# A change to a kernel

A Trainium2 kernel in raw Bass. Each change is traced through the code before it is run; then its result is given, and at the end why.

## The inputs

From the reference program:

~~~python
kernel_name = 'mk_adaln_d1_jaxref_r8_fc2da2'
_drawn_inputs = setup_inputs
def setup_inputs(seed: int=0):
    np.random.seed(seed)
    _w = jnp.asarray
    def _L0_attn_setup():
        import math
        import jax, jax.numpy as jnp
        import numpy as np
        N_HEADS = 16
        LOCAL_HEADS = 8
        GLOBAL_HEADS = N_HEADS - LOCAL_HEADS
        WINDOW = 32
        NEG_INF = -1e+30
        key = jax.random.key(seed)
        ks = jax.random.split(key, 6)
        B, S, E = (1, 512, 128)
        inp = {'hidden_states': jax.random.normal(ks[0], (B, S, E), dtype=jnp.float32), 'Wq': jax.random.normal(ks[1], (E, E), dtype=jnp.float32) * (1.0 / math.sqrt(E)), 'Wk': jax.random.normal(ks[2], (E, E), dtype=jnp.float32) * (1.0 / math.sqrt(E)), 'Wv': jax.random.normal(ks[3], (E, E), dtype=jnp.float32) * (1.0 / math.sqrt(E)), 'Wo': jax.random.normal(ks[4], (E, E), dtype=jnp.float32) * (1.0 / math.sqrt(E)), 'bo': jnp.zeros((E,), dtype=jnp.float32)}
        return inp
    _L0_attn_in = _L0_attn_setup()
    def _L0_ffn_setup():
        import jax, jax.numpy as jnp
        import numpy as np
        E = 16
        H = 128
        F = 256
        TOP_K = 1
        B, S = (2, 128)
        key = jax.random.key(seed)
        ks = jax.random.split(key, 7)
        s = 0.02
        return {'hidden_states': jax.random.normal(ks[0], (B, S, H), jnp.float32), 'w_router': jax.random.normal(ks[1], (E, H), jnp.float32) * s, 'gate_up_proj': jax.random.normal(ks[2], (E, H, 2 * F), jnp.float32) * s, 'down_proj': jax.random.normal(ks[3], (E, F, H), jnp.float32) * s, 'w_gate': jax.random.normal(ks[4], (F, H), jnp.float32) * s, 'w_up': jax.random.normal(ks[5], (F, H), jnp.float32) * s, 'w_down': jax.random.normal(ks[6], (H, F), jnp.float32) * s}
    _L0_ffn_in = _L0_ffn_setup()
    _L0_c = _w((lambda *s: np.random.randn(*s).astype(np.float32) * 0.05)(4, 128))
    _L0_wmod = _w((lambda *s: np.random.randn(*s).astype(np.float32) * 0.05)(128, 6 * 128) * 128 ** (-0.5))
    _d = {'L0_attn_hidden_states': _L0_attn_in['hidden_states'], 'L0_attn_Wq': _L0_attn_in['Wq'], 'L0_attn_Wk': _L0_attn_in['Wk'], 'L0_attn_Wv': _L0_attn_in['Wv'], 'L0_attn_Wo': _L0_attn_in['Wo'], 'L0_attn_bo': _L0_attn_in['bo'], 'L0_ffn_w_router': _L0_ffn_in['w_router'], 'L0_ffn_gate_up_proj': _L0_ffn_in['gate_up_proj'], 'L0_ffn_down_proj': _L0_ffn_in['down_proj'], 'L0_ffn_w_gate': _L0_ffn_in['w_gate'], 'L0_ffn_w_up': _L0_ffn_in['w_up'], 'L0_ffn_w_down': _L0_ffn_in['w_down'], 'L0_c': _L0_c, 'L0_wmod': _L0_wmod}
    _x0 = _d['L0_attn_hidden_states']
    _d['L0_attn_hidden_states'] = jax.random.normal(jax.random.fold_in(jax.random.key(seed), 1), (4, 1024, 128), dtype=_x0.dtype)
    del _x0
    return _d
def setup_inputs(seed=0):
    import zlib
    import numpy as np
    out = dict(_drawn_inputs(seed))
    spreads = {'L0_attn_bo': (0.0, 0.324)}
    factors = {'L0_ffn_w_router': 8.0,
     'L0_ffn_gate_up_proj': 8.0,
     'L0_ffn_down_proj': 8.0,
     'L0_ffn_w_gate': 8.0,
     'L0_ffn_w_up': 8.0,
     'L0_ffn_w_down': 8.0}
    for name, (base, spread) in spreads.items():
        noise = np.random.default_rng([zlib.crc32(name.encode()), seed]).standard_normal(out[name].shape)
        drawn = base * np.exp(spread * noise) if base else spread * noise
        out[name] = jnp.asarray(drawn.astype(out[name].dtype))
    for name, factor in factors.items():
        out[name] = (out[name] * factor).astype(out[name].dtype)
    return out
~~~

## The kernel

This version passes the check below. Parts that the changes do not touch are left out, as marked.

~~~python
from contextlib import ExitStack
import concourse.bass as bass
from concourse import mybir
F32 = mybir.dt.float32
BF16 = mybir.dt.bfloat16
I32 = mybir.dt.int32
ALU = mybir.AluOpType
ACT = mybir.ActivationFunctionType
AX = mybir.AxisListType
P = 128
B, S, E = 4, 1024, 128
TPB = S // P
NT = B * TPB
# ... lines 14 to 17 left out
NE, F = 16, 256
# ... lines 19 to 27 left out
WE = 2 * F + 2 * E
REGION = B * S + P
RW = E + 1
ONES = 1 + 0x3F80 / 2 ** 23
HALF = 512
def adaln_kernel(nc, x, wqT, wkT, wvT, woT, bo, wrT, gate_up, down, wgT, wuT, wdT, cT, wmod, out):
    ctx = ExitStack()
    with ctx:
# ... lines 36 to 43 left out
        x_sb = sb("x_sb", [P, NT, E])
# ... lines 45 to 51 left out
        mod_rows = sb("mod_rows", [P, B, 4, E])
        attn_sb = sb("attn_sb", [P, NT, E])
        dense_w = dict(wo=sb("wo", [P, E]), wr=sb("wr", [P, NE]), wg=sb("wg", [P, F]), wu=sb("wu", [P, F]),
                       wd=sb("wd", [P, 2, E]), wo_gated=sb("wo_gated", [P, B, E]),
                       wd_gated=sb("wd_gated", [P, B, 2, E]), blank=sb("blank", [P, 2 * NE, RW]))
        bo_sb = sb("bo_sb", [P, E])
        work = sb("work", [P, 31000])
        sorted_d = nc.dram_tensor("sorted_d", [NE * REGION + NE * P, RW], F32, kind="Internal").ap()
        expert_d = nc.dram_tensor("expert_d", [(NT + 2 * NE) * P, E], F32, kind="Internal").ap()
        s_setup_stored = setup(nc, sem, psum, work, x, x_sb, wqT, wkT, wvT, bo, bo_sb, cT, wmod, ident, identb, mask_qk, mask_kq,
              mask_lq, mask_lk, mod_cols, mod_rows, q_parts_d, k_parts_d, v_d)
        attention(nc, sem, psum, work, attn_sb, ident, identb, mask_qk, mask_kq, mask_lq, mask_lk, q_parts_d,
                  k_parts_d, v_d, s_setup_stored, x_sb, bo_sb, mod_rows, dense_w, woT, wrT, wgT, wuT, wdT, sorted_d)
        feed_forward(nc, sem, psum, work, x_sb, attn_sb, ident, mod_cols, mod_rows, dense_w, gate_up, down,
# ... lines 66 to 70 left out
def setup(nc, sem, psum, work, x, x_sb, wqT, wkT, wvT, bo, bo_sb, cT, wmod, ident, identb, mask_qk, mask_kq,
          mask_lq, mask_lk, mod_cols, mod_rows, q_parts_d, k_parts_d, v_d):
# ... lines 73 to 79 left out
    wq_sb, wk_sb, wv_sb = part(E), part(E), part(E)
    wmod_sb = part(6 * E)
# ... lines 82 to 88 left out
    xn = part(TPB * E).rearrange("p (t e) -> p t e", t=TPB)
# ... lines 90 to 118 left out
    with nc.Block() as block:
        @block.sync
        def _(sp):
# ... lines 122 to 124 left out
            sp.dma_start(x_sb[:, 0:TPB, :], xv[0]).then_inc(s_x0, 16)
            sp.dma_start(c_sb, cT).then_inc(s_wm, 16)
            sp.dma_start(wmod_sb, wmod).then_inc(s_wm, 16)
            for b in range(1, B):
                sp.dma_start(x_sb[:, b * TPB:(b + 1) * TPB, :], xv[b]).then_inc(s_x, 16)
            with sp.Fori(0, B) as b:
                cols = bass.ds(b * S, S)
# ... lines 132 to 136 left out
                sp.dma_start(v_d[bass.ds(b, 1)].rearrange("o p n -> (o p) n"),
# ... lines 138 to 192 left out
        def _(act):
# ... lines 194 to 232 left out
            for b in range(B):
                act.wait_ge(s_rows, b + 1)
                act.activation(mod_rows[:, b], psum[:, b % 2, :].rearrange("p (j e) -> p j e", j=4),
                               ACT.Copy).then_inc(s_rowsb, 1)
        @block.vector
        def _(dve):
            dve.sem_inc(s_rest, 4)
            set_ones(dve, 1)
            def statistics(b):
                for t in range(TPB):
                    dve.bn_stats(stats[:, t, :], x_sb[:, bass.ds(b * TPB + t, 1), :].rearrange("p o e -> p (o e)"))\
# ... lines 244 to 249 left out
                dve.tensor_scalar(ve, mv[:, :, 1], EPS, None, ALU.add).then_inc(s_ve, 1)
            def norm(b):
# ... lines 252 to 254 left out
                for t in range(TPB):
                    n = dve.tensor_scalar(xn[:, t, :], x_sb[:, bass.ds(b * TPB + t, 1), :].rearrange("p o e -> p (o e)"),
                                          mv[:, t, 0:1], rstd[:, t:t + 1], ALU.subtract, ALU.mult)
                n.then_inc(s_xn, 1)
            def copy_mod(b):
                dve.tensor_copy(mod_b, mod_cols[:, 0:2, bass.ds(b, 1)].rearrange("p j o -> p (j o)")).then_inc(s_modb, 1)
# ... lines 261 to 263 left out
            dve.tensor_scalar(c_exp, c_exp, 1.0, None, ALU.add).then_inc(s_c, 1)
# ... lines 265 to 267 left out
            dve.tensor_tensor(c_silu, c_exp, c_sb, ALU.mult).then_inc(s_c, 1)
            dve.wait_ge(s_c, 3)
            dve.tensor_copy(c_bc, c_silu.unsqueeze(2).broadcast_to([P, B, P])).then_inc(s_c, 1)
# ... lines 271 to 273 left out
            for j in (1, 3):
                dve.tensor_scalar(mod_cols[:, j, :], mod_cols[:, j, :], 1.0, None, ALU.add).then_inc(s_mod, 1)
# ... lines 276 to 280 left out
            def step(b):
                def rest_of(n, w, cols):
# ... lines 283 to 285 left out
                    dve.scalar_tensor_tensor(out=rest[:, w, cols], in0=psum[:, 2 + n, :],
                                             scalar=SCALE if w == 0 else 1.0, in1=q_parts[:, w, 0, cols],
                                             op0=ALU.mult, op1=ALU.subtract).then_inc(s_rest, 1)
# ... lines 289 to 306 left out
            dve.tensor_scalar(mod_rows[:, :, 2, :], mod_rows[:, :, 2, :], 1.0, None, ALU.add).then_inc(s_mod, 1)
        @block.tensor
        def _(pe):
            pe.wait_ge(s_wm, 32)
            pe.wait_ge(s_c, 3)
            for n, j in enumerate((0, 1, 3, 4)):
                mm = pe.matmul(psum[:, 4, n * B:(n + 1) * B], wmod_sb[:, j * E:(j + 1) * E], c_silu, start=True, stop=True)
# ... lines 314 to 343 left out
            for b in range(B):
                if b > 1:
                    pe.wait_ge(s_rowsb, b - 1)
                pe.matmul(psum[:, b % 2, :], c_bc[:, b, :], wmod_sb[:, 2 * E:6 * E], start=True, stop=True).then_inc(s_rows, 1)
# ... lines 348 to 370 left out
def slot_steps(with_next):
    steps = []
    for kb in range(TPB):
        for part in range(4 if kb < 4 else 2):
            steps.append(("score_g", kb, part))
            if part == (2 if kb < 4 else 1) and kb:
                steps += [("weigh_g", kb - 1, half) for half in range(0 if kb <= 4 else 1, 2)]
# ... lines 378 to 410 left out
def attention(nc, sem, psum, work, attn_sb, ident, identb, mask_qk, mask_kq, mask_lq, mask_lk, q_parts_d,
              k_parts_d, v_d, s_setup_stored, x_sb, bo_sb, mod_rows, dense_w, woT, wrT, wgT, wuT, wdT, sorted_d):
# ... lines 413 to 432 left out
    sign = part(B * E).rearrange("p (b m) -> p b m", b=B)
    size = part(B * E).rearrange("p (b m) -> p b m", b=B)
    s_init = sem("attention_memory_set")
    s_gates = sem("gate_steps")
# ... lines 437 to 450 left out
    s_dense_w, s_dense_steps, s_blank = sem("dense_weights_in"), sem("dense_weights_gated"), sem("blank_rows_out")
# ... lines 452 to 469 left out
    with nc.Block() as block:
        @block.sync
        def _(sp):
            def load(b, u, quad):
                h0, to = 4 * (u + NU * quad), slice(4 * quad, 4 * quad + 4)
                cols = bass.ds(b * S, S)
                def parts(of, i0, i1):
                    return of[h0:h0 + 4, i0:i1, :, cols].rearrange("h i d s -> (i d) h s")
                for r in range(NPART):
                    row = r * NPART * D
                    sp.dma_start(q_rep[u][row:row + NPART * D, to, :], parts(q_parts_d, 0, NPART)).then_inc(s_load[u][quad], 16)
                    cut = row + (NPART - r) * D
                    sp.dma_start(k_rep[u][row:cut, to, :], parts(k_parts_d, r, NPART)).then_inc(s_load[u][quad], 16)
                    if r:
                        sp.dma_start(k_rep[u][cut:row + NPART * D, to, :], parts(k_parts_d, 0, r)).then_inc(s_load[u][quad], 16)
                vals = v_d[bass.ds(b, 1)].rearrange("o p (t h w) -> (o p) t h w", t=TPB, h=H)
                sp.dma_start(v_u[u][:, :, to, :], vals[:, :, h0:h0 + 4, :]).then_inc(s_load[u][quad], 16)
            def rows(u, quad, unit):
                sp.wait_ge(s_mrows[quad], unit + 1)
                for i in range(NPART):
                    sp.dma_start(q_rep[u][KS + i:KS + i + 1, 4 * quad:4 * quad + 4, :],
                                 m_rows[quad][i * 4 * TPB:(i + 1) * 4 * TPB, :]).then_inc(s_m[quad], 16)
            sp.sem_inc(s_m[L], 16)
            load(0, 0, G)
            load(0, 0, L)
            for s, value in s_setup_stored:
                sp.wait_ge(s, value)
            for name, w in (("wo", woT), ("wr", wrT), ("wg", wgT), ("wu", wuT)):
                sp.dma_start(dense_w[name][:, :], w).then_inc(s_dense_w, 16)
            sp.dma_start(dense_w["wd"][:, :, :], wdT.rearrange("(c p) e -> p c e", p=P)).then_inc(s_dense_w, 16)
            load(0, 1, G)
            rows(0, G, 0)
            load(0, 1, L)
            sp.wait_ge(s_zero, 3)
            sp.dma_start(sorted_d[NE * REGION:, :].rearrange("(r p) e -> p r e", p=P),
                         dense_w["blank"][:, NE:2 * NE, :]).then_inc(s_blank, 16)
            def slot(b, u, s, more):
                rows(u, L, s)
                if not isinstance(b, int):
                    sp.wait_ge(s_weigh, s * STEPS + TPB + 2)
                    load(b + 1, u, G)
                if more:
                    rows(1 - u, G, s + 1)
                if not isinstance(b, int):
                    sp.wait_ge(s_weigh, s * STEPS + STEPS + 2)
                    load(b + 1, u, L)
            over_slots(sp, slot)
            sp.wait_ge(s_blank, 16)
            for quad in (G, L):
                sp.wait_ge(s_m[quad], B * NU * ROWS + 16 * quad)
        @block.gpsimd
        def _(pool):
            def split(quad, unit):
                pool.wait_ge(s_max[quad], unit + 1)
                m = maxima[quad][:, :, 0:TPB]
                n = unit * 8 + quad * 4
                pool.tensor_tensor(m_parts[quad][:, 0], zero, m, ALU.subtract).then_inc(s_split, 1)
                pool.wait_ge(s_split, n + 1)
                pool.tensor_tensor(left[quad], m, m_parts[quad][:, 0], ALU.add).then_inc(s_split, 1)
                pool.wait_ge(s_split, n + 2)
                pool.tensor_tensor(m_parts[quad][:, 1], zero, left[quad], ALU.subtract).then_inc(s_split, 1)
                pool.wait_ge(s_split, n + 3)
                pool.tensor_tensor(left[quad], left[quad], m_parts[quad][:, 1], ALU.add).then_inc(s_split, 1)
                pool.wait_ge(s_split, n + 4)
                pool.tensor_tensor(m_parts[quad][:, 2], zero, left[quad], ALU.subtract).then_inc(s_mparts[quad], 1)
            pool.memset(zero, 0.0).then_inc(s_zero, 1)
            pool.memset(dense_w["blank"][:, :, 0:E], 0.0).then_inc(s_zero, 1)
            pool.iota(dense_w["blank"][:, :, E:E + 1].bitcast(I32), pattern=[[P, 2 * NE], [0, 1]], base=NT * P,
                      channel_multiplier=1).then_inc(s_zero, 1)
            pool.wait_ge(s_zero, 3)
            for j in (0, 3):
                g = mod_rows[:, :, j, :]
                for i, (out, a, b, op) in enumerate(((sign, g, 0.0, ALU.is_ge), (sign, sign, 2.0, ALU.mult),
                                                     (sign, sign, 1.0, ALU.subtract), (size, g, sign, ALU.mult),
                                                     (size, size, 0.25, ALU.max), (g, size, sign, ALU.mult))):
                    if isinstance(b, float):
                        pool.tensor_scalar(out, a, b, None, op).then_inc(s_gates, 1)
                    else:
                        pool.tensor_tensor(out, a, b, op).then_inc(s_gates, 1)
                    pool.wait_ge(s_gates, (0 if j == 0 else 6) + i + 1)
            for b in range(B):
                pool.tensor_tensor(size[:, b, :], mod_rows[:, b, 0, :], bo_sb[:, :], ALU.mult).then_inc(s_gates, 1)
            pool.wait_ge(s_gates, 12 + B)
            split(G, 0)
            split(L, 0)
            def slot(b, u, s, more):
                n = 0
                for step in slot_steps(more):
                    if step[0] == "score_g":
                        _, kb, i = step
                        heads = slice(i, i + 1) if kb < 4 else slice(2 * i, 2 * i + 2)
                        diagonal = probs[kb % 2][:, heads, 0:P]
                        pool.wait_ge(s_exp, s * SCORES + n + 3)
                        pool.sem_inc(s_seen, 1)
                        pool.affine_select(out=diagonal, in_=diagonal, compare_op=ALU.is_ge, fill=0.0, base=0,
                                           pattern=[[0, heads.stop - heads.start], [1, P]],
                                           channel_multiplier=-1).then_inc(s_masked, 1)
                        n += 1
                    elif step[0] == "score_l":
                        kt = step[1]
                        to = local_weights(kt)
                        done = s * STEPS + 2 * kt
                        pool.wait_ge(s_exp, s * SCORES + n + 3)
                        pool.sem_inc(s_seen, 1)
                        pool.affine_select(out=to[:, :, 0:P], in_=to[:, :, 0:P], compare_op=ALU.is_ge, fill=0.0, base=0,
                                           pattern=[[0, 4], [1, P]], channel_multiplier=-1).then_inc(s_banded, 1)
                        pool.wait_ge(s_banded, done + 1)
                        pool.sem_inc(s_seen, 1)
                        late = to[:, :, WINDOW:min(BAND, S - kt * P)]
                        pool.affine_select(out=late, in_=late, compare_op=ALU.is_ge, fill=0.0, base=0,
                                           pattern=[[0, 4], [-1, min(BAND, S - kt * P) - WINDOW]],
                                           channel_multiplier=1).then_inc(s_banded, 1)
                        n += 1
                    elif step == MAXIMA_G[-1]:
# ... lines 584 to 600 stand in the diff
            act.sem_inc(s_out_free, 1)
            def slot(b, u, s, more):
                n = r = turned = 0
                for step in slot_steps(more):
                    if step[0] in ("max_g", "max_l", "turn_m", "turn_o"):
                        r += 1
                        turned = r if step[0] == "turn_o" else turned
                    elif step[0] in ("score_g", "score_l"):
                        kt = step[1] + (TPB if step[0] == "score_l" else 0)
                        to = probs[kt % 2] if kt < TPB else local_weights(kt - TPB)
                        bank = 2 * (n % 2)
                        act.wait_ge(s_score, s * SCORES + n + 1)
                        first = step[0] == "score_l" or step[2] == 0
                        if first:
                            act.wait_ge(s_weigh, s * STEPS + (kt + 1 if kt < TPB else 2 if kt < TPB + EARLY else TPB))
                        if step[0] == "score_l":
                            w = min(BAND, S - step[1] * P)
                            dst = to[:, :, 0:w].rearrange("p (a c) q -> p a c q", a=2)
                            src = psum[:, bank:bank + 2, 0:2 * BAND].rearrange("p a (c q) -> p a c q", c=2)[:, :, :, 0:w]
                        elif step[1] < 4:
                            cols = S - step[1] * P
                            dst = to[:, step[2], 0:cols]
                            src = psum[:, bank:bank + 2, :].rearrange("p a q -> p (a q)")[:, 0:cols]
                        else:
                            cols = S - step[1] * P
                            dst = to[:, 2 * step[2]:2 * step[2] + 2, 0:cols]
                            src = psum[:, bank:bank + 2, 0:cols]
                        act.activation(dst, src, ACT.Exp).then_inc(s_exp, 1)
                        n += 1
                    elif step[0] == "out":
                        act.wait_ge(s_weigh, s * STEPS + (step[1] + 1) * TPB + 2)
                        act.wait_ge(s_ring, RING_A + s * RING + turned)
                        act.activation(o_sb, psum[:, 6:8, :].rearrange("p a q -> p (a q)"), ACT.Copy).then_inc(s_out_free, 1)
            over_slots(act, slot)
        @block.vector
        def _(dve):
            dve.memset(psum[:, 6:8, :], 0.0).then_inc(s_init, 1)
            dve.sem_inc(s_ring_free, 2)
            def run(step, s, n, place):
                kind = step[0]
                bank = psum[:, place]
                dve.wait_ge(s_ring, n + 1)
                if kind == "max_g":
                    _, h, i = step
                    pieces, (first, by, count) = MAX_BANKS[i]
                    cols = pieces[0][2]
                    dve.tensor_reduce(maxima[G][:, h, first:first + by * (count - 1) + 1:by],
                                      bank[:, 0:count * cols].rearrange("p (c k) -> p c k", c=count), AX.X,
                                      ALU.max).then_inc(s_ring_free, 1)
                elif kind == "max_l":
                    _, h = step
                    dve.tensor_reduce(maxima[L][:, h, 0:TPB], bank.rearrange("p (t k) -> p t k", t=TPB), AX.X,
                                      ALU.max).then_inc(s_ring_free, 1)
                elif kind == "turn_m":
                    quad = step[1]
                    if s is not None:
                        dve.wait_ge(s_m[quad], (s + 1) * ROWS if quad == G else s * ROWS + 16)
                    dve.tensor_copy(m_rows[quad][0:96, :], bank.bitcast(BF16)[0:96, 0:P]).then_inc(s_mrows[quad], 1)
                    dve.wait_ge(s_mrows[quad], 1 if s is None else s + 2 - quad)
                    dve.sem_inc(s_ring_free, 1)
            def after(step, n):
                if step == ("max_g", 3, len(MAX_BANKS) - 1):
                    dve.wait_ge(s_ring_free, n + 3)
                    m = maxima[G]
                    dve.tensor_tensor(m[:, :, 4:8], m[:, :, 4:8], m[:, :, 8:12], ALU.max).then_inc(s_max[G], 1)
                elif step == ("max_l", 3):
                    dve.wait_ge(s_ring_free, n + 3)
                    dve.sem_inc(s_max[L], 1)
            assert RING_A % 2
            for n, step in enumerate(FIRST):
                run(step, None, n, first_bank(n))
                after(step, n)
            def slot(b, u, s, more):
                n = 0
                for step in slot_steps(more):
                    if step[0] in ("max_g", "max_l", "turn_m"):
                        run(step, s, RING_A + s * RING + n, ring_bank(n))
                        after(step, RING_A + s * RING + n)
                        n += 1
                    elif step[0] == "turn_o":
# ... lines 681 to 687 left out
                        dve.tensor_tensor(
                            attn_sb[:, bass.ds(b * TPB + 4 * c, 4), h0 * D:(h0 + 4) * D].rearrange("p t (h d) -> p t h d", h=4),
                            bank[:, :, :, 0:D], inv[c].unsqueeze(3).broadcast_to([P, 4, 4, D]),
                            ALU.mult).then_inc(s_ring_free, 1)
# ... lines 692 to 694 left out
        def _(pe):
# ... lines 696 to 742 left out
            def slot(b, u, s, more):
                n = r = 0
                for step in slot_steps(more):
# ... lines 746 to 775 left out
                    elif kind == "weigh_g":
                        _, kb, half = step
                        done = (4 * (kb + 1) if kb < 4 else 16 + 2 * (kb - 3))
                        pe.wait_ge(s_masked, s * SCORES_G + done)
                        if kb == 0 and half == 0:
                            pe.wait_ge(s_out_free, s * 2 + 1)
                        q0 = max(kb * P, half * HALF)
                        w = (half + 1) * HALF - q0
                        for h in range(4):
                            mm = pe.matmul(psum[32 * h:32 * h + VW, 6 + half, q0 - half * HALF:HALF], v_u[u][:, kb, h, :],
                                           probs[kb % 2][:, h, q0 - kb * P:q0 - kb * P + w], start=kb == 0,
                                           stop=kb == (3 if half == 0 else 7), skip_group_check=True)
                        if half == 1:
                            mm.then_inc(s_weigh, 1)
                    elif kind == "weigh_l":
# ... lines 791 to 795 left out
                        for half in range(2):
                            q0, q1 = max(kt * P, half * HALF), min(end, (half + 1) * HALF)
                            if q1 <= q0:
                                continue
                            first = kt == 0 or (half == 1 and kt == 3)
                            for h in range(4):
                                mm = pe.matmul(psum[32 * h:32 * h + VW, 6 + half, q0 - half * HALF:q1 - half * HALF],
# ... lines 803 to 819 left out
def feed_forward(nc, sem, psum, work, x_sb, attn_sb, ident, mod_cols, mod_rows, dense_w, gate_up, down,
# ... lines 821 to 829 left out
    dense(nc, sem, psum, x_sb, attn_sb, ident, mod_cols, mod_rows, dense_w, gate_up, down, sorted_d, w_all,
# ... lines 831 to 833 left out
    combine(nc, sem, x_sb, attn_sb, mod_rows, expert_d, out)
def dense(nc, sem, psum, x_sb, attn_sb, ident, mod_cols, mod_rows, dense_w, gate_up, down, sorted_d, w_all,
          expert, tile_row, part):
    wr, wg, wu = dense_w["wr"][:, :], dense_w["wg"][:, :], dense_w["wu"][:, :]
    wo_gated, wd_gated = dense_w["wo_gated"], dense_w["wd_gated"]
# ... lines 839 to 844 left out
    h2m, cb_row = part(HALF), part(E)
# ... lines 846 to 851 left out
    before, ones = part(P // 2).bitcast(BF16), part(P // 2).bitcast(BF16)
# ... lines 853 to 879 left out
    def half(b, c, more=0):
        return b * 2 + c + more, b + (c + more) // 2, (c + more) % 2
    def tiles_of(t, b, c):
        return t[:, bass.ds(b * TPB + 4 * c, 4), :]
# ... lines 884 to 891 left out
    def blank_tails(eng, parity):
        eng.wait_ge(s_freed, 1)
        for e in range(parity, NE, 2):
            row = eng.value_load(free_i[0:1, e:e + 1], min_val=0, max_val=NE * REGION - P)
            eng.dma_start(sorted_d[bass.ds(row, P), :], dense_w["blank"][:, e, :]).then_inc(s_tail, 16)
    with nc.Block() as block:
        @block.sync
        def _(sp):
            w_e = w_all.rearrange("p (e w) -> p e w", e=NE)
            sp.dma_start(w_e[:, :, 0:2 * F], gate_up.rearrange("e h f -> h e f")).then_inc(s_ew, 16)
            for f in range(2):
                sp.dma_start(w_e[:, :, 2 * F + f * E:2 * F + (f + 1) * E],
# ... lines 904 to 908 left out
        def _(pool):
# ... lines 910 to 919 left out
            def norm(b, c, more):
                n, _, _ = half(b, c, more)
                pool.wait_ge(s_ve, n + 1)
                pool.tensor_tensor(rstd, ve, half_neg, ALU.pow).then_inc(s_rstd, 1)
            def scale(b, c, more):
                n, _, _ = half(b, c, more)
                pool.wait_ge(s_xn, n + 1)
                pool.tensor_tensor(h2m.rearrange("p (t e) -> p t e", t=4), xn.rearrange("p (t e) -> p t e", t=4),
                                   cb_row.unsqueeze(1).broadcast_to([P, 4, E]), ALU.mult).then_inc(s_h2m, 1)
# ... lines 929 to 940 left out
            def step(b, c):
                n, _, _ = half(b, c)
# ... lines 943 to 949 left out
                for t in range(4):
                    pool.indirect_dma_start(sorted_d[:, :], bass.IndirectOffsetOnAxis(ap=pos[c][:, t:t + 1], axis=0),
# ... lines 952 to 956 left out
        def _(act):
            def copy_attn(b, c, more):
                n, b2, c2 = half(b, c, more)
# ... lines 960 to 962 left out
            def copy_attnT(b, c, more):
                n, _, _ = half(b, c, more)
# ... lines 965 to 968 left out
            def modulate(b, c, more):
                n, b2, _ = half(b, c, more)
# ... lines 971 to 981 left out
            def step(b, c):
                n, _, _ = half(b, c)
# ... lines 984 to 998 left out
        def _(dve):
# ... lines 1000 to 1004 left out
            def copy_mod(b):
                dve.tensor_copy(mod_b, mod_cols[:, 2:4, bass.ds(b, 1)].rearrange("p j o -> p (j o)")).then_inc(s_modb, 1)
            def copy_row(b):
                dve.tensor_copy(cb_row, mod_rows[:, bass.ds(b, 1), 2, :].rearrange("p o e -> p (o e)")).then_inc(s_row, 1)
            def residual(b, c, more):
                n, b2, c2 = half(b, c, more)
                x4 = tiles_of(x_sb, b2, c2)
                dve.wait_ge(s_y, n + 1)
                dve.tensor_tensor(x4, psum[:, 1, :].rearrange("p (t e) -> p t e", t=4), x4, ALU.add).then_inc(s_x2, 1)
                dve.wait_ge(s_x2, n + 1)
                dve.tensor_copy(ve, half_neg).then_inc(s_aggr, 1)
                for t in range(4):
                    dve.bn_stats(stats[:, t, :], x_sb[:, bass.ds(b2 * TPB + 4 * c2 + t, 1), :].rearrange("p o e -> p (o e)"))\
# ... lines 1018 to 1023 left out
                dve.tensor_scalar(ve, mv[:, :, 1], EPS, None, ALU.add).then_inc(s_ve, 1)
            def norm(b, c, more):
                n, b2, c2 = half(b, c, more)
# ... lines 1027 to 1030 left out
                for t in range(4):
                    st = dve.tensor_scalar(xn[:, t * E:(t + 1) * E],
                                           x_sb[:, bass.ds(b2 * TPB + 4 * c2 + t, 1), :].rearrange("p o e -> p (o e)"),
                                           mv[:, t, 0:1], rstd[:, t:t + 1], ALU.subtract, ALU.mult)
                st.then_inc(s_xn, 1)
            def make_h2(b, c, more):
                n, b2, c2 = half(b, c, more)
                dve.wait_ge(s_h2m, n + 1)
                dve.tensor_tensor(tiles_of(attn_sb, b2, c2), h2m.rearrange("p (t e) -> p t e", t=4),
                                  mod_rows[:, bass.ds(b2, 1), 1, :].broadcast_to([P, 4, E]), ALU.add).then_inc(s_h2, 1)
# ... lines 1041 to 1047 left out
            def step(b, c):
                n, _, _ = half(b, c)
# ... lines 1050 to 1055 left out
                low = lower.unsqueeze(1).broadcast_to(shape)
# ... lines 1057 to 1059 left out
                then(dve.tensor_tensor(pick, logits, top.unsqueeze(2).broadcast_to(shape), ALU.is_equal))
                then(dve.tensor_tensor(pick, pick, low, ALU.mult))
                then(dve.tensor_reduce(best, pick, AX.X, ALU.max))
                then(dve.tensor_tensor(pick, low, best.unsqueeze(2).broadcast_to(shape), ALU.is_equal))
# ... lines 1064 to 1068 left out
                dve.tensor_tensor(act_s, psum[:, 6:8, :], silu, ALU.mult).then_inc(s_act, 1)
# ... lines 1070 to 1079 left out
                dve.tensor_tensor(rows[c][:, :, 0:E], tiles_of(attn_sb, b, c),
                                  gate_of.unsqueeze(2).broadcast_to([P, 4, E]), ALU.mult).then_inc(s_rows, 1)
                dve.tensor_copy(rows[c][:, :, E:E + 1].bitcast(I32),
                                token[:, bass.ds(b * TPB + 4 * c, 4)].unsqueeze(2).bitcast(I32))
                dve.wait_ge(s_rank, n + 1)
                then(dve.tensor_tensor(placed, psum[:, 2, 4 * NE:8 * NE].rearrange("p (t e) -> p t e", t=4),
                                       free_row.unsqueeze(1).broadcast_to(shape), ALU.add))
                then(dve.tensor_tensor(placed, placed, pick, ALU.mult))
                then(dve.tensor_reduce(pos_f, placed, AX.X, ALU.add))
                dve.tensor_copy(pos[c], pos_f).then_inc(s_pos, 1)
                then(dve.tensor_reduce(added, psum[:, 2, 8 * NE:12 * NE].rearrange("p (t e) -> p e t", t=4), AX.X, ALU.add))
                then(dve.tensor_tensor(free_row, free_row, added, ALU.add))
                x4 = tiles_of(x_sb, b, c)
                dve.wait_ge(s_dn, n + 1)
                dve.tensor_tensor(x4, psum[:, 0, :].rearrange("p (t e) -> p t e", t=4), x4, ALU.add).then_inc(s_x3, 1)
# ... lines 1095 to 1106 left out
            table(dve.tensor_tensor(cmp_n, count.unsqueeze(2).broadcast_to([P, NE, NT]),
                                   steps_of.unsqueeze(1).broadcast_to([P, NE, NT]), ALU.is_gt))
            table(dve.tensor_reduce(tiles, cmp_n, AX.X, ALU.add))
            cmp_e = cmp[:, 0:NE * NE].rearrange("p (e f) -> p e f", e=NE)
            table(dve.tensor_tensor(cmp_e, tri16, tiles.unsqueeze(1).broadcast_to([P, NE, NE]), ALU.mult))
            table(dve.tensor_reduce(ends, cmp_e, AX.X, ALU.add))
            cmp_s = cmp.rearrange("p (s e) -> p s e", s=ET)
            all_ends = ends.unsqueeze(1).broadcast_to([P, ET, NE])
            table(dve.tensor_tensor(cmp_s, slots.unsqueeze(2).broadcast_to([P, ET, NE]), all_ends, ALU.is_ge))
            table(dve.tensor_reduce(expert_f, cmp_s, AX.X, ALU.add))
            table(dve.tensor_tensor(cmp_s, cmp_s, all_ends, ALU.mult))
            table(dve.tensor_reduce(start_f, cmp_s, AX.X, ALU.max))
            table(dve.tensor_tensor(start_f, slots, start_f, ALU.subtract))
            table(dve.tensor_scalar(start_f, start_f, float(P), None, ALU.mult))
            table(dve.tensor_scalar(row_f, expert_f, float(REGION), None, ALU.mult))
            table(dve.tensor_tensor(row_f, row_f, start_f, ALU.add))
# ... lines 1123 to 1126 left out
        def _(pe):
            def turn_attn(b, c, more):
                n, _, _ = half(b, c, more)
# ... lines 1130 to 1137 left out
            def project(b, c, more):
                n, b2, _ = half(b, c, more)
# ... lines 1140 to 1142 left out
                for t in range(4):
                    mm = pe.matmul(psum[:, 1, tile[t]], attnT[:, tile[t]],
                                   wo_gated[:, bass.ds(b2, 1), :].rearrange("p o e -> p (o e)"), start=True, stop=True)
                mm.then_inc(s_y, 1)
            def turn_norm(b, c, more):
                n, _, _ = half(b, c, more)
# ... lines 1149 to 1161 left out
            def step(b, c):
                n, _, _ = half(b, c)
# ... lines 1164 to 1187 left out
                for t in range(3):
                    mm = pe.matmul(psum[:, 2, (5 + t) * NE:8 * NE], ones, pick_b[:, t:t + 1, :].broadcast_to([P, 3 - t, NE]),
# ... lines 1190 to 1194 left out
                for t in range(4):
                    for f in range(2):
                        mm = pe.matmul(psum[:, 0, tile[t]], act_s[:, f, tile[t]],
                                       wd_gated[:, bass.ds(b, 1), f, :].rearrange("p o e -> p (o e)"),
# ... lines 1199 to 1201 left out
def experts(nc, sem, psum, ident, sorted_d, expert_d, w_all, expert, tile_row, part):
# ... lines 1203 to 1228 left out
    with nc.Block() as block:
        @block.sync
        def _(sp):
            def load(i, c):
                row = sp.value_load(tile_row[0:1, bass.ds(i * 8 + c, 1)], min_val=0, max_val=NE * REGION + NE * P - P)
                sp.dma_start(h_in[c % 8], sorted_d[bass.ds(row, P), :]).then_inc(s_in[c % 8], 16)
# ... lines 1235 to 1241 left out
        def _(pool):
            def step(i, c):
                wait(pool, s_yout, i, 8, c + 1)
                pool.sem_inc(s_told, 1)
                pool.indirect_dma_start(expert_d[:, :],
                                        bass.IndirectOffsetOnAxis(ap=h_in[c % 8][:, E:E + 1].bitcast(I32), axis=0),
# ... lines 1248 to 1276 left out
        def _(dve):
            def copy_weights(i, c):
                if exists(i, c):
                    e = dve.value_load(expert[0:1, bass.ds(i * 8 + c, 1)], min_val=0, max_val=NE - 1)
                    wait(dve, s_y, i, 8, c - 3)
                    dve.tensor_copy(w_tile[c % 4], w_all[:, bass.ds(e * WE, WE)]).then_inc(s_w, 1)
            def mult(i, c):
                if exists(i, c):
                    wait(dve, s_silu, i, 8, c + 1)
                    wait(dve, s_y, i, 8, c - 1)
                    dve.tensor_tensor(act_e[c % 2], psum[:, 2 + c % 2, 2 * P:4 * P], silu_e[c % 2], ALU.mult).then_inc(s_act, 1)
            def step(i, c):
                copy_weights(i, c + 3)
                mult(i, c + 1)
            for c in range(3):
                copy_weights(0, c)
            mult(0, 0)
            over_tiles(dve, step)
        @block.tensor
        def _(pe):
            def turn(i, c):
                if exists(i, c):
                    wait(pe, s_in[c % 8], i, 16, (c // 8) * 16 + 16)
                    wait(pe, s_hT, i, 8, c - 1)
                    pe.transpose(psum[:, c % 2, 0:P], h_in[c % 8][:, 0:E], ident[:, :]).then_inc(s_turn, 1)
# ... lines 1302 to 1310 left out
            def down(i, c):
                wait(pe, s_act, i, 8, c + 1)
                wait(pe, s_yout, i, 8, c - 1)
                for f in range(2):
                    mm = pe.matmul(psum[:, 4 + c % 2, 0:P], act_e[c % 2][:, f * P:(f + 1) * P],
                                   w_tile[c % 4][:, 2 * F + f * E:2 * F + (f + 1) * E], start=f == 0, stop=f == 1)
# ... lines 1317 to 1325 left out
def combine(nc, sem, x_sb, attn_sb, mod_rows, expert_d, out):
# ... lines 1327 to 1331 left out
    def gate(eng, b):
        y = attn_sb[:, b * TPB:(b + 1) * TPB, :]
        eng.wait_ge(s_got[b], 16)
        eng.tensor_tensor(y, y, mod_rows[:, b:b + 1, 3, :].broadcast_to([P, TPB, E]), ALU.mult).then_inc(s_gated[b], 1)
    with nc.Block() as block:
        @block.sync
        def _(sp):
            for b in range(B):
                sp.dma_start(attn_sb[:, b * TPB:(b + 1) * TPB, :], expert_v[:, b]).then_inc(s_got[b], 16)
            for b in range(B):
                sp.wait_ge(s_sum, b + 1)
                sp.dma_start(out_v[:, b], x_sb[:, b * TPB:(b + 1) * TPB, :]).then_inc(s_out, 16)
# ... lines 1344 to 1349 left out
        def _(dve):
            for b in range(B):
                y = attn_sb[:, b * TPB:(b + 1) * TPB, :]
                x8 = x_sb[:, b * TPB:(b + 1) * TPB, :]
# ... lines 1354 to 1356 left out
                dve.tensor_tensor(x8, x8, y, ALU.add).then_inc(s_sum, 1)
def kernel(L0_attn_hidden_states, L0_attn_Wq, L0_attn_Wk, L0_attn_Wv, L0_attn_Wo, L0_attn_bo, L0_ffn_w_router,
# ... lines 1359 to 1376 left out
    out = nc.dram_tensor("out_dram", (B, S, E), F32, kind="ExternalOutput").ap()
# ... lines 1378 to 1380 left out
~~~

## The check

Each version is built for the chip and then run in the instruction-level simulator with its race detector on. The run must end, and the outputs must be finite and agree with the reference within bounds. A version can fail by a data race, a semaphore race, a deadlock, NaN or inf, wrong values, a read of memory that it has not written, or a refusal by the build. The simulator fills memory that was never written with NaN and refuses most reads of bytes that still belong to an earlier tile.

## Change 1, to the kernel above

~~~diff
--- before.py
+++ after.py
@@ -584,17 +584,10 @@
                         split(G, s + 1)
                     elif step == MAXIMA_L[-1]:
                         split(L, s + 1)
+                half = x_sb[:, bass.ds(b * TPB + 4 * u, 4), :]
+                pool.tensor_tensor(half, half, size[:, bass.ds(b, 1), :].broadcast_to([P, 4, E]),
+                                   ALU.add).then_inc(s_gates, 1)
             over_slots(pool, slot)
-            for b in range(B):
-                xb = x_sb[:, b * TPB:(b + 1) * TPB, :]
-                pool.tensor_tensor(xb, xb, size[:, b, :].unsqueeze(1).broadcast_to([P, TPB, E]),
-                                   ALU.add).then_inc(s_gates, 1)
-            pool.wait_ge(s_dense_w, 80)
-            for b in range(B):
-                pool.tensor_tensor(dense_w["wo_gated"][:, b], dense_w["wo"][:, :], mod_rows[:, b, 0, :],
-                                   ALU.mult).then_inc(s_dense_steps, 1)
-                pool.tensor_tensor(dense_w["wd_gated"][:, b], dense_w["wd"][:, :, :],
-                                   mod_rows[:, b, 3:4, :].broadcast_to([P, 2, E]), ALU.mult).then_inc(s_dense_steps, 1)
         @block.scalar
         def _(act):
             act.sem_inc(s_exp, 2)
~~~

### Trace

1. The single hunk is on the pool queue in `attention`. (a) It adds to `slot` one `tensor_tensor` on `half = x_sb[:, bass.ds(b * TPB + 4 * u, 4), :]` with `size[:, bass.ds(b, 1), :]`, incrementing `s_gates`. (b) It removes the loop after `over_slots` that added `size` to all of `x_sb`. (c) It removes `pool.wait_ge(s_dense_w, 80)`. (d) It removes the loop that writes `dense_w["wo_gated"]` and `dense_w["wd_gated"]` and increments `s_dense_steps`.

2. Coverage of the new add. TPB = 8. At b=0, u=0 it touches tiles 0..3; at b=0, u=1 tiles 4..7; at b=2, u=0 tiles 16..19; at b=3, u=1 tiles 28..31. The waits `B * NU * ROWS` and the buffer pair `u`, `1 - u` point to eight slots, so each of the 32 tiles is added once. The body of `over_slots` is left out, and no printed line contradicts this.

3. Shape and engine. `half` is [128, 4, 128]; `size[:, ds(b,1), :]` is [128, 1, 128] broadcast to [128, 4, 128]. Both lie in SBUF, which GpSimd can reach. `bass.ds` with a loop value on `x_sb` already appears on the vector engine. The operands are legal.

4. Is `size` complete by then? Its last writers are the four products with `bo_sb`, numbers 13 to 16 of `s_gates`. `pool.wait_ge(s_gates, 12 + B)` waits for 16 before `split(G, 0)`, hence before any slot. The Trainium skill's GPSIMD reference says that consecutive Pool instructions are no barrier between cores; here the wait supplies the order, and later adds touch disjoint tiles of `x_sb`.

5. Does something else use `x_sb` during attention? The printed DMA loads of `x_sb` belong to setup, and the printed attention code reads it nowhere else. Could the count of `s_gates` upset a wait? The printed waits go up to 16 and all precede the slots; afterwards it climbs to 24 instead of 20, with no printed waiter on those values. The add's neighbours are the affine selects and `split`, which write other buffers.

6. The removed wait. Sync issues five loads, `wo`, `wr`, `wg`, `wu`, `wd`, each `.then_inc(s_dense_w, 16)`, which makes 80. The removed pool line was the only printed waiter. At the end sync waits for `s_blank` and `s_m`, not for `s_dense_w`. As the skill's DMA page has it, only a full completion increment shows that the data landed, and an issue on the same queue shows nothing. So `dense`, which takes `wr`, `wg`, `wu` from `dense_w`, has no printed wait on `s_dense_w` itself. Those loads are issued early in attention, so the data would in practice be present.

7. The removed writers. Who writes `wo_gated` now? It is allocated as `sb("wo_gated", [P, B, E])`, a tensor of its own outside `work`. No DMA in the printed list targets it: the list has only `wo`, `wr`, `wg`, `wu`, then `wd`. The removed `pool.tensor_tensor(dense_w["wo_gated"][:, b], ...)` was the printed writer; `wd_gated` was likewise written only there. Nothing replaces either, and the diff adds no other line.

8. Who reads them? In `dense`, `wo_gated = dense_w["wo_gated"]`, and `project` runs `pe.matmul(psum[:, 1, tile[t]], attnT[:, tile[t]], wo_gated[:, bass.ds(b2, 1), :]...)`. For b2 = 0, t = 0 this reads 128 columns on 128 partitions that nothing wrote. Later `wd_gated[:, bass.ds(b, 1), f, :]` feeds the down projection. Memory never written holds NaN.

9. Might `s_dense_steps` cause a hang first? It was raised 8 times. No printed wait on it exists and it is not passed to `feed_forward`; a waiter in left-out lines of attention cannot be ruled out but is not shown.

10. Ranking. The slot-wise bias add itself looks sound. The unwritten `wo_gated` is read on every schedule at the first `project`, ahead of the normalised data that router and dense weights act on in the dependency chain. The removed `s_dense_w` wait comes second. The forecast is failure by a read of never-written memory.

Verdict before the run: it reads memory that it has not written, or goes out of bounds (chance of passing: 2 in 100).

### Result

The version read memory that it had not written, or went out of bounds.

~~~text
RuntimeError: Attempt to read data for sbuf tensor wo_gated (id: 21) accessed memory that's uninitialized
~~~

## Trying a fix

Steps 7 and 8 found it: the message's `wo_gated` (its id 21) is the tensor that `project` reads after the change removed its only printed writer. The restored loop must cover `wd_gated` too, behind the wait for 80 of step 6; the slot-wise add stays.

~~~diff
--- before.py
+++ after.py
@@ -589,4 +589,10 @@
                                    ALU.add).then_inc(s_gates, 1)
             over_slots(pool, slot)
+            pool.wait_ge(s_dense_w, 80)
+            for b in range(B):
+                pool.tensor_tensor(dense_w["wo_gated"][:, b], dense_w["wo"][:, :], mod_rows[:, b, 0, :],
+                                   ALU.mult).then_inc(s_dense_steps, 1)
+                pool.tensor_tensor(dense_w["wd_gated"][:, b], dense_w["wd"][:, :, :],
+                                   mod_rows[:, b, 3:4, :].broadcast_to([P, 2, E]), ALU.mult).then_inc(s_dense_steps, 1)
         @block.scalar
         def _(act):
~~~

All four slices of both gated weights are written again, after five loads of 16 each have landed, and `s_dense_steps` again reaches 8. The slot-wise adds are kept; over eight slots they bring `s_gates` to 24, past its last printed wait at 16. The remaining risk is that the first fault hid another: the left-out body of `over_slots` may not visit each half once, or a left-out line may use `x_sb`. Both seem unlikely. Chance of passing: 91 in 100.

The patched version passed the check.

The pass confirms that both gated tensors are written before their reads and that the slot-wise add may stay; it was not run on a chip. The patch cures the fault and gives up no part of moving the bias add. The restored block would also fit after `pool.wait_ge(s_gates, 12 + B)`, where the gates are final, but no run shown tested that place. The wait for 80 was not tested apart from the products. The forecast's doubt about `over_slots` rested on left-out lines.

## Why change 1 failed

Memory must be written before it is read; the rule comes from the stated check. Before the change, the pool products after `over_slots` supplied the write, and `pool.wait_ge(s_dense_w, 80)` ahead of them kept them behind the weight loads.

A chip would be harmed too (not run): by the code, the attention projection would multiply by whatever bytes lay in that SBUF range instead of the gated weights.

The trace in hindsight. The trace's forecast was right. Steps 7 and 8 decided it, and they hold.

Step 2 rested on the left-out body of `over_slots`, and step 9 on unseen lines. The result closes step 9's doubt, since the run reached the uninitialized read rather than hanging first. The pass of the patched version, which keeps the add in the slot, supports steps 2 to 5 in the simulator. The removed `s_dense_w` wait that step 6 names was never shown to be a fault by a run of its own: the failing run stopped at the unwritten tensor, and the patched version waits for 80.

To carry over. When a change deletes a block while moving part of its work, list every tensor the block wrote and every wait it held. For each tensor that is still read, find a remaining writer before its first reader, and for each wait whose order an access still needs, find what now supplies that order.
